# A change to a kernel

A Trainium2 kernel in raw Bass. Each change is traced through the code before it is run; then its result is given, and at the end why.

## The inputs

From the reference program:

~~~python
kernel_name = 'mk_seq_preln_d1_jaxref_r8_e315f4'
~~~

The reference program's inputs, by name, type and shape:

~~~text
L0_attn_x: float32 [1, 2048, 128]
L0_attn_W_in: float32 [576, 128]
L0_attn_dw_weight: float32 [256, 4]
L0_attn_dw_bias: float32 [256]
L0_attn_W_bc: float32 [4096, 256]
L0_attn_W_out: float32 [128, 256]
L0_attn_skip: float32 [256]
L0_attn_A_log: float32 [32, 32]
L0_attn_dt_bias: float32 [32]
L0_ffn_W1: float32 [512, 128]
L0_ffn_b1: float32 [512]
L0_ffn_W2: float32 [128, 512]
L0_ffn_b2: float32 [128]
L0_ffn_scale: float32 []
~~~

## The kernel

This version passes the check below. Parts that the changes do not touch are left out, as marked.

~~~python
from contextlib import ExitStack
import numpy as np
import concourse.bass as bass
from concourse import mybir
F32 = mybir.dt.float32
BF16 = mybir.dt.bfloat16
ALU = mybir.AluOpType
ACT = mybir.ActivationFunctionType
P = 128
T = 2048
DM = 128
DI = 256
NH = 32
NS = 32
DH = DI // NH
KC = 4
FF = 512
L = 32
TB = 256
NB = T // TB
CH = TB // L
G = NH // 4
GC = G * CH
HG = GC // 2
TT = T // P
NQ = 4
U = G * TB
LN_EPS = 1e-5
NORM_EPS = 1e-8
DT_MIN, DT_MAX, K_MAX = 1e-4, 0.1, 0.5
FG = 4
FT = T // FG
def mixer_kernel(nc, a):
    with ExitStack() as ctx:
        def sb(name, shape, dt=F32):
            return ctx.enter_context(nc.sbuf_tensor(name, shape, dt))
        def sem(name):
            return ctx.enter_context(nc.semaphore(name))
# ... lines 39 to 41 left out
        conv_w = sb("conv_w", [P, 2, KC])
        conv_b = sb("conv_b", [P, 2])
# ... lines 44 to 51 left out
        one = sb("one", [P, 1])
# ... lines 53 to 59 left out
        xt = sb("xt", [P, 2, DM])
        raw = sb("raw", [P, NQ, GC, L])
        x4b = sb("x4b", [3 * NH, TB], BF16)
        rt = sb("rt", [P, TB])
        rt_hi = sb("rt_hi", [P, TB], BF16)
        rt_mid = sb("rt_mid", [P, TB], BF16)
        rt_lo = sb("rt_lo", [P, TB], BF16)
        rt3 = sb("rt3", [3 * NH, NQ, TB], BF16)
        pd = sb("pd", [P, GC, L + 1])
        pi = sb("pi", [P, GC, L + 1])
        bt = sb("bt", [P, GC, L + 1])
        alpha = sb("alpha", [P, GC, L])
        rec_t = sb("rec_t", [P, 2, 2, HG])
        Z = sb("Z", [P, 2, GC, L + 1])
        S = sb("S", [P, 2, GC, L + 1])
        E = sb("E", [P, 2, GC, L])
        C = sb("C", [P, 2, GC, L])
        psi_end = sb("psi_end", [P, 2, 2, G, CH])
        VR = sb("VR", [P, 2, TB + KC - 1])
        V = sb("V", [P, 2, TB])
        GS = sb("GS", [P, 2, TB])
        YG = sb("YG", [P, 2, TB])
        carry = sb("carry", [P, 2, G, DH])
        st_t = sb("st_t", [P, 2, G, DH])
        st_z = sb("st_z", [P, 2, G, DH])
        st_s = sb("st_s", [P, 2, G, DH])
        vb = sb("vb", [P, 2, 2, G, 4 * DH])
        VT = YG[:, :, :].rearrange("p a (c l) -> p a c l", l=L)
        raw_flat = raw[:, :].rearrange("p q a l -> p q (a l)")
        kraw = [raw_flat[:, 0, 1024 * gh:1024 * gh + 512].rearrange("p (a m) -> p a m", m=4 * DH) for gh in range(2)]
        kin = raw_flat[:, 2, 0:1024].rearrange("p (c k g d) -> p c k g d", c=CH, k=2, g=G)
        hist = raw_flat[:, 3, 0:1024].rearrange("p (c k g d) -> p c k g d", c=CH, k=2, g=G)
        st = [carry] + [hist[:, c] for c in range(1, CH)] + [carry]
        GM = raw[:, 0]
        ub = raw[:, 1]
        ET = raw[:, 2:4]
        sq = C[:, 0].rearrange("p a b -> p (a b)").rearrange("p (k c) -> p k c", k=2)
        xT4 = raw[:, 0].rearrange("p a b -> p (a b)")
        xres = raw[:, 2].rearrange("p a b -> p (a b)")
        xsplit = [raw[:, 1].rearrange("p a b -> p (a b)").bitcast(BF16)[:, T * k:T * k + T] for k in range(2)]
        xsplit.append(raw[:, 3].rearrange("p a b -> p (a b)").bitcast(BF16)[:, 0:T])
# ... lines 101 to 114 left out
        ps = ctx.enter_context(nc.psum_tensor("ps", [P, 8, 512], F32))
        psf = ps[:, :, :].rearrange("p b c -> p (b c)")
        def slot(gh):
            return psf[:, 1024 * gh:1024 * gh + 1024]
        def slot3(gh):
            return slot(gh).rearrange("p (a l) -> p a l", l=L)
# ... lines 121 to 131 left out
        pd_ready = sem("pd_ready")
        ln_ready = sem("ln_ready")
        pi_ready = sem("pi_ready")
        newton = sem("newton")
# ... lines 136 to 141 left out
        conv_step = sem("conv_step")
        tail_ready = sem("tail_ready")
        v_ready = sem("v_ready")
        vt_ready = sem("vt_ready")
# ... lines 146 to 150 left out
        rt_step = sem("rt_step")
        rt3_ready = sem("rt3_ready")
        r_mm = sem("r_mm")
        normed = sem("normed")
        ec = sem("ec")
        ec_pool = sem("ec_pool")
        et_ready = sem("et_ready")
        psi_ready = sem("psi_ready")
        ub_zero = sem("ub_zero")
        ub_ready = sem("ub_ready")
        begun = sem("begun")
        clearing = sem("clearing")
        g_mm = sem("g_mm")
        gm_ready = sem("gm_ready")
        k_mm = sem("k_mm")
        kraw_ready = sem("kraw_ready")
        kin_ready = sem("kin_ready")
        st_step = sem("st_step")
        st_ready = sem("st_ready")
        vb_ready = sem("vb_ready")
        y_mm = sem("y_mm")
        yg_step = sem("yg_step")
# ... lines 173 to 184 left out
        REC = 2 * 2 * L
        EC = 22
        RT = 7
        PRO_XN = 2 * TT + 2 + 1
        PRO_EXP = 2 * TT + 2 + TT + 3
        PRO_PAR = PRO_EXP + 21
        PRO_SPLIT = PRO_PAR + 4
        PRO_ACT = 1 + 4 + 3 + 4
        FV_XN = 4 + TT
# ... lines 194 to 197 left out
        NLOAD = len(loads) + 7
        @block.sync
        def _(sp):
# ... lines 201 to 207 left out
            for half in range(2):
                sp.dma_start(w_bc[:, half, :], a["w_bc"][half]).then_inc(w_loaded, 16)
            xtiles = a["x"].rearrange("(b i p) d -> b p i d", i=2, p=P)
            x4_dram = a["x4"]
# ... lines 212 to 215 left out
            for k in range(3):
                if k == 0:
                    sp.wait_ge(pro, PRO_SPLIT)
                sp.dma_start(a["x4b"][NH * k:NH * k + NH, :], xsplit[k][0:NH, :]).then_inc(x4_stored, 16)
            sp.wait_ge(x4_stored, 64)
            x4b_blocks = a["x4b"].rearrange("p (b t) -> b p t", t=TB)
            def block_rows(b):
                sp.dma_start(x4[:, :], x4_blocks[b]).then_inc(x4_ready, 16)
                sp.dma_start(x4b[:, :], x4b_blocks[b]).then_inc(x4_ready, 16)
                sp.wait_ge(x_loaded, 16)
                sp.wait_ge(x1_ready, b + 1)
                sp.dma_start(xt[:, :, :], xtiles[b]).then_inc(xt_loaded, 16)
            def scale_rows(b):
                for k, part in enumerate((rt_hi, rt_mid, rt_lo)):
                    sp.wait_ge(rt_step, RT * b + (4, 6, 7)[k])
                    for q in range(NQ):
                        sp.dma_start(rt3[NH * k:NH * k + NH, q, :],
                                     part[NH * q:NH * q + NH, :]).then_inc(rt3_ready, 16)
            block_rows(0)
            scale_rows(0)
            with sp.Fori(1, NB) as b:
# ... lines 237 to 239 left out
                scale_rows(b)
            sp.wait_ge(w_mm, 8 * NB)
            sp.dma_start(w1, a["w1"]).then_inc(ffn_w, 16)
            sp.dma_start(w2, a["w2"]).then_inc(ffn_w, 16)
# ... lines 244 to 254 left out
        def _(pe):
            def d_rows(b):
                pe.wait_ge(x4_ready, 32 * b + 32)
                pe.wait_ge(normed, 8 * b)
                for gh in range(2):
                    for g4 in range(4):
                        g = 4 * gh + g4
                        mm = pe.matmul(slot(gh)[:, TB * g4:TB * g4 + TB], coef[:, P * g:P * g + P], x4[:, :],
                                       start=True, stop=True)
                    mm.then_inc(coef_mm, 1)
            def dt_rows(b):
                for gh in range(2):
                    pe.wait_ge(d_out, 2 * b + gh + 1)
                    for g4 in range(4):
                        g = 4 * gh + g4
                        mm = pe.matmul(slot(gh)[:, TB * g4:TB * g4 + TB], sel3[:, P * g:P * g + P], x4b[:, :],
                                       start=True, stop=True)
                    mm.then_inc(coef_mm, 1)
            def value_gate(b):
                pe.wait_ge(gm_ready, 8 * b)
                for k in range(2):
                    for half in range(2):
                        col = DI * k + P * half
                        mm = pe.matmul(ps[:, 6 + k, TB * half:TB * half + TB], w_in[:, col:col + P],
                                       xnT[:, bass.ts(b, TB)], start=True, stop=True)
                    mm.then_inc(val_mm, 1)
            def bc_products(b):
                def sums(k):
                    q, gh = k // 2, k % 2
                    pe.wait_ge(sq_ready, 8 * b + k + 1)
                    for g4 in range(4):
                        g = 4 * gh + g4
                        mm = pe.matmul(ps[32 * q:32 * q + 32, 4, 0:TB], band[:, 28 - 4 * g:60 - 4 * g],
                                       sq[:, k % 2, TB * g4:TB * g4 + TB], start=(g == 0), stop=(g == G - 1))
                    mm.then_inc(nrm_mm, 1)
                pe.wait_ge(v_ready, 2 * b + 2)
                pe.wait_ge(coef_used, 10 * b + 10)
                pe.wait_ge(yg_step, 3 * b)
                for k in range(8):
                    q, gh = k // 2, k % 2
                    if k >= 2:
                        pe.wait_ge(raw_ready, 8 * b + k - 1)
                    for g4 in range(4):
                        col = (q * G + 4 * gh + g4) * P
                        for half in range(2):
                            mm = pe.matmul(slot(gh)[:, TB * g4:TB * g4 + TB], w_bc[:, half, col:col + P],
                                           V[:, half, :], start=(half == 0), stop=(half == 1))
                    mm.then_inc(w_mm, 1)
                    if k >= 1:
                        sums(k - 1)
                sums(7)
            def scales(b):
                pe.wait_ge(raw_ready, 8 * b + 8)
                pe.wait_ge(rt3_ready, 192 * (b + 1))
                for k in range(8):
                    gh, q = k // 4, k % 4
                    if k >= 2:
                        pe.wait_ge(normed, 8 * b + k - 1)
                    for g4 in range(4):
                        g = 4 * gh + g4
                        mm = pe.matmul(slot(k % 2)[:, TB * g4:TB * g4 + TB], sel3[:, P * g:P * g + P], rt3[:, q, :],
                                       start=True, stop=True)
                    mm.then_inc(r_mm, 1)
            def scores(b, gh):
                pe.wait_ge(ec, EC * b + 11 * gh + 11)
                pe.wait_ge(ec_pool, 6 * b + 3 * gh + 3)
                pe.wait_ge(kraw_ready, 2 * b + gh + 1)
                if gh == 0:
                    pe.wait_ge(x1_ready, b + 1)
                    pe.wait_ge(vr_ready, b + 1)
                    pe.wait_ge(gate_ready, b + 1)
                else:
                    pe.wait_ge(gm_ready, 8 * b + 4)
                pe.sem_inc(begun, 1)
                for m in range(HG // 4):
                    for r in range(4):
                        for comp in range(2):
                            for j in range(4):
                                bank = (j + r) % 4
                                gc = HG * gh + (HG // 4) * bank + m
                                rows = slice(32 * j, 32 * j + 32)
                                mm = pe.matmul(ps[rows, 4 + bank, L * m:L * m + L], E[rows, comp, gc, :],
                                               C[rows, comp, gc, :], start=(comp == 0), stop=(comp == 1))
                mm.then_inc(g_mm, 1)
            def chunk_inputs(b, gh):
                pe.wait_ge(et_ready, 4 * b + 2 * gh + 2)
                pe.wait_ge(ub_ready, 32 * b + 16 * gh + 16)
                if gh == 0:
                    pe.wait_ge(root, b + 1)
                else:
                    pe.wait_ge(gm_ready, 8 * b + 4)
                pe.sem_inc(begun, 1)
                for c in range(CH):
                    for comp in range(2):
                        for g4 in range(4):
                            gc = (4 * gh + g4) * CH + c
                            col = 4 * DH * (2 * c + comp)
                            mm = pe.matmul(ps[32 * g4:32 * g4 + 32, 4, col:col + 4 * DH], ET[:, comp, gc, :],
                                           ub[:, gc, :], start=True, stop=True)
                mm.then_inc(k_mm, 1)
            def outputs(b):
                pe.wait_ge(gm_ready, 8 * b + 8)
                for c in range(CH):
                    pe.wait_ge(vb_ready, 32 * b + 4 * c + 5)
                    for g in range(G):
                        gc = g * CH + c
                        out = ps[32 * (g % 4):32 * (g % 4) + 32, 4, (g // 4) * TB + c * L:(g // 4) * TB + c * L + L]
                        pe.matmul(out, ub[:, gc, :], GM[:, gc, :], start=True, stop=False)
                        pe.matmul(out, vb[:, c % 2, 0, g, :], C[:, 0, gc, :], start=False, stop=False)
                        mm = pe.matmul(out, vb[:, c % 2, 1, g, :], C[:, 1, gc, :], start=False, stop=True)
                    mm.then_inc(y_mm, 1)
                pe.wait_ge(yg_step, 3 * b + 3)
                for i in range(2):
                    for half in range(2):
                        mm = pe.matmul(ps[:, 5, DM * i:DM * i + DM], YG[:, half, P * i:P * i + P], w_out[:, half, :],
                                       start=(half == 0), stop=(half == 1))
                mm.then_inc(out_mm, 1)
# ... lines 372 to 388 left out
            bc_products(0)
            scales(0)
            with pe.Fori(1, NB) as b:
                d_rows(b)
                chunk_inputs(b - 1, 0)
                scores(b - 1, 0)
                dt_rows(b)
                chunk_inputs(b - 1, 1)
                scores(b - 1, 1)
                outputs(b - 1)
                value_gate(b)
                bc_products(b)
                scales(b)
            for gh in range(2):
# ... lines 403 to 408 left out
            pe.wait_ge(lt_moved, 16)
            pe.wait_ge(x1_ready, NB + 1)
            def token(t, lo=0, n=DM, step=1):
                return lt[0:1, (t - 1) * DM + lo:(t - 1) * DM + lo + (n - 1) * step + 1:step]
# ... lines 413 to 419 left out
            def hidden(f):
                for hb in range(4):
                    pe.wait_ge(fa, f + 2)
                    pe.wait_ge(fv, FV_XN + 3)
                    k = 4 * f + hb
                    if k >= 2:
                        pe.wait_ge(h_ready, k - 1)
                    pe.matmul(ps[:, 6 + k % 2, :], w1[:, P * hb:P * hb + P], xn2T[:, FT * f:FT * f + FT],
                              start=True, stop=True).then_inc(h_mm, 1)
# ... lines 429 to 443 left out
        def _(act):
            def d_copies(b):
                for gh in range(2):
                    act.wait_ge(coef_mm, 4 * b + gh + 1)
                    if gh == 0:
                        act.wait_ge(rec_a, REC * b)
                    act.activation(bt[:, HG * gh:HG * gh + HG, 1:], slot3(gh), ACT.Copy).then_inc(d_out, 1)
            def inverse_products(b):
                act.wait_ge(pd_ready, b + 1)
                act.activation(bt[:, :, 1:], pd[:, :, 1:], ACT.Ln).then_inc(ln_ready, 1)
                act.wait_ge(ln_ready, b + 1)
                act.activation(pi[:, :, 1:], bt[:, :, 1:], ACT.Exp, scale=-1.0).then_inc(pi_ready, 1)
            def front(b):
                act.wait_ge(val_mm, 2 * b + 1)
                act.wait_ge(tail_ready, b + 1)
                act.activation(VR[:, :, KC - 1:], ps[:, 6, :].rearrange("p (h t) -> p h t", h=2),
                               ACT.Copy).then_inc(vr_ready, 1)
                act.wait_ge(val_mm, 2 * b + 2)
                act.wait_ge(yg_step, 3 * b)
                act.activation(GS[:, :, :], ps[:, 7, :].rearrange("p (h t) -> p h t", h=2),
                               ACT.Silu).then_inc(gate_ready, 1)
                act.wait_ge(conv_step, 8 * b + 8)
                for half in range(2):
                    act.activation(V[:, half, :], YG[:, half, :], ACT.Silu,
                                   bias=conv_b[:, half:half + 1]).then_inc(v_ready, 1)
                for k in range(8):
                    q, gh = k // 2, k % 2
                    act.wait_ge(w_mm, 8 * b + k + 1)
                    if k >= 2:
                        act.wait_ge(nrm_mm, 8 * b + k - 1)
                    if k == 4:
                        act.wait_ge(st_ready, 16 * b + 1)
                    act.activation(sq[:, k % 2, :], slot(gh), ACT.Square).then_inc(sq_ready, 1)
                    act.activation(raw[:, q, HG * gh:HG * gh + HG, :], slot3(gh), ACT.Copy).then_inc(raw_ready, 1)
                act.wait_ge(nrm_mm, 8 * b + 8)
                act.activation(rt[:, :], ps[:, 4, 0:TB], ACT.Sqrt).then_inc(root, 1)
            def values(b, gh):
                act.wait_ge(ub_zero, 2 * b + gh + 1)
                act.wait_ge(vt_ready, b + 1)
                for j in range(4):
                    for g4 in range(4):
                        gc = (4 * gh + g4) * CH
                        act.activation(ub[32 * j:32 * j + 32, gc:gc + CH, DH * j:DH * j + DH],
                                       VT[32 * g4:32 * g4 + 32, gh, :, DH * j:DH * j + DH],
                                       ACT.Copy).then_inc(ub_ready, 1)
            def input_copy(b, gh):
                act.wait_ge(k_mm, 2 * b + gh + 1)
                act.activation(kraw[gh], ps[:, 4, :].rearrange("p (a m) -> p a m", m=4 * DH),
                               ACT.Copy).then_inc(kraw_ready, 1)
            def input_moves(b, gh):
                act.wait_ge(kraw_ready, 2 * b + gh + 1)
                for j in range(4):
                    for g4 in range(4):
                        act.activation(kin[32 * j:32 * j + 32, :, :, 4 * gh + g4, :].rearrange("p c k d -> p (c k) d"),
                                       kraw[gh][32 * g4:32 * g4 + 32, :, DH * j:DH * j + DH],
                                       ACT.Copy).then_inc(kin_ready, 1)
            def spread_states(b):
                for c in range(CH):
                    act.wait_ge(st_ready, 16 * b + 2 * c + 1)
                    if c >= 2:
                        act.wait_ge(y_mm, 8 * b + c - 1)
                    for j in range(4):
                        rows = slice(32 * j, 32 * j + 32)
                        act.activation(vb[rows, c % 2, :, :, DH * j:DH * j + DH], st[c][rows],
                                       ACT.Copy).then_inc(vb_ready, 1)
            act.wait_ge(pro, 2 * TT + 1)
            act.activation(ln_rstd[:, :], ln_mv[:, :, 1], ACT.Sqrt).then_inc(pro_act, 1)
            for k in range(4):
                act.wait_ge(pro_pe, 4 * k + 4)
                act.activation(xnT[:, 512 * k:512 * k + 512], ps[:, k, :], ACT.Copy).then_inc(pro_act, 1)
            act.wait_ge(w_loaded, 16 * NLOAD)
            act.wait_ge(pro, PRO_EXP)
# ... lines 516 to 519 left out
            for k in range(4):
                act.activation(xT4[:, 512 * k:512 * k + 512], ps[:, k, :], ACT.Copy).then_inc(pro_act, 1)
            d_copies(0)
            inverse_products(0)
            front(0)
            values(0, 0)
            with act.Fori(1, NB) as b:
                d_copies(b)
                input_copy(b - 1, 0)
                input_moves(b - 1, 0)
                values(b - 1, 1)
                inverse_products(b)
                input_copy(b - 1, 1)
                input_moves(b - 1, 1)
                spread_states(b - 1)
                front(b)
                values(b, 0)
            input_copy(NB - 1, 0)
            input_moves(NB - 1, 0)
            values(NB - 1, 1)
            input_copy(NB - 1, 1)
            input_moves(NB - 1, 1)
            spread_states(NB - 1)
            act.wait_ge(fv, 2)
            act.activation(ln_rstd[:, :], ln_mv[:, :, 1], ACT.Sqrt).then_inc(fa, 1)
            for k in range(FG):
                act.wait_ge(fp, 4 * k + 4)
                act.activation(xn2T[:, 512 * k:512 * k + 512], ps[:, k, :], ACT.Copy).then_inc(fa, 1)
            for k in range(4 * FG):
                f, hb = k // 4, k % 4
# ... lines 550 to 552 left out
                act.activation(hT[:, f % 2, hb, :], ps[:, 6 + k % 2, :], ACT.Gelu,
                               bias=b1[:, hb:hb + 1]).then_inc(h_ready, 1)
        @block.gpsimd
        def _(pool):
            def sums(b, gh):
                r = slice(HG * gh, HG * gh + HG)
                pool.wait_ge(ec, EC * b + 11 * gh + 4)
                pool.tensor_tensor(E[:, 1, r], C[:, 0, r], E[:, 1, r], ALU.subtract).then_inc(ec_pool, 1)
                pool.wait_ge(ec, EC * b + 11 * gh + 6)
                pool.tensor_tensor(E[:, 0, r], E[:, 0, r], C[:, 1, r], ALU.subtract).then_inc(ec_pool, 1)
                pool.wait_ge(ec, EC * b + 11 * gh + 9)
                pool.tensor_tensor(C[:, 0, r], C[:, 0, r], raw[:, 0, r], ALU.add).then_inc(ec_pool, 1)
                pool.wait_ge(ec, EC * b + 11 * gh + 11)
                pool.sem_inc(clearing, 1)
                pool.memset(ub[:, r], 0.0).then_inc(ub_zero, 1)
            def states(b):
                pool.wait_ge(kin_ready, 32 * b + 32)
                pool.wait_ge(psi_ready, 2 * b + 2)
                for c in range(CH):
                    pool.wait_ge(st_ready, 16 * b + 2 * c + 1)
                    pool.tensor_tensor(st_t[:, :], st[c][:, :], kin[:, c], ALU.add).then_inc(st_step, 1)
                    pool.wait_ge(st_step, 24 * b + 3 * c + 1)
                    for i, dst in enumerate((st_z, st_s)):
                        m = psi_end[:, i, :, :, c].unsqueeze(3).broadcast_to([P, 2, G, DH])
                        pool.tensor_tensor(dst[:, :], st_t[:, :], m, ALU.mult).then_inc(st_step, 1)
                    if c == CH - 1:
                        pool.wait_ge(vb_ready, 32 * b + 5)
                    for i, src in enumerate((st_z, st_s)):
                        pool.wait_ge(st_step, 24 * b + 3 * c + 2 + i)
                        pool.tensor_tensor(st[c + 1][:, i], src[:, 0], src[:, 1], ALU.add).then_inc(st_ready, 1)
            pool.memset(bt[:, :, 0:1], 0.0).then_inc(zeroed, 1)
            pool.memset(VR[:, :, 0:KC - 1], 0.0).then_inc(zeroed, 1)
            pool.memset(carry[:, :], 0.0).then_inc(st_ready, 1)
            pool.memset(vb[:, :], 0.0).then_inc(vb_ready, 1)
            pool.memset(Z[:, 0, :, 0:1], 1.0).then_inc(zeroed, 1)
            pool.memset(Z[:, 1, :, 0:1], 0.0).then_inc(zeroed, 1)
            pool.memset(S[:, 0, :, 0:1], 0.0).then_inc(zeroed, 1)
            pool.memset(S[:, 1, :, 0:1], 1.0).then_inc(zeroed, 1)
            pool.memset(one[:, :], 1.0).then_inc(zeroed, 1)
            pool.wait_ge(zeroed, 7)
            pool.wait_ge(pro_act, PRO_ACT)
            for gh in range(2):
                sums(0, gh)
            with pool.Fori(1, NB) as b:
                states(b - 1)
                for gh in range(2):
                    sums(b, gh)
            states(NB - 1)
        @block.vector
        def _(dve):
            def coefficients(b, between):
                dve.wait_ge(d_out, 2 * b + 2)
                dve.tensor_tensor_scan(pd[:, :, :].rearrange("p a l -> p (a l)"), bt[:, :, :].rearrange("p a l -> p (a l)"),
                                       one[:, 0:1].broadcast_to([P, GC * (L + 1)]), 1.0, ALU.mult, ALU.max
                                       ).then_inc(pd_ready, 1)
                between()
                dve.wait_ge(pi_ready, b + 1)
                dve.tensor_tensor(bt[:, :, 1:], pd[:, :, 1:], pi[:, :, 1:], ALU.mult).then_inc(newton, 1)
                for g in range(G):
                    r = slice(CH * g, CH * g + CH)
                    if g % 4 == 0:
                        dve.wait_ge(coef_mm, 4 * b + 3 + g // 4)
                    dve.scalar_tensor_tensor(out=alpha[:, r], in0=slot3(g // 4)[:, CH * (g % 4):CH * (g % 4) + CH],
                                             scalar=a_ch[:, g:g + 1], in1=pd[:, r, 0:L], op0=ALU.mult,
                                             op1=ALU.mult).then_inc(coef_used, 1)
                dve.wait_ge(newton, 2 * b + 1)
                dve.scalar_tensor_tensor(out=pi[:, :, 1:], in0=bt[:, :, 1:], scalar=2.0, in1=pi[:, :, 1:],
                                         op0=ALU.subtract, op1=ALU.mult, reverse0=True).then_inc(newton, 1)
                dve.wait_ge(newton, 2 * b + 2)
                for gh in range(2):
                    r = slice(HG * gh, HG * gh + HG)
                    dve.tensor_tensor(bt[:, r, 1:], slot3(gh), pi[:, r, 1:], ALU.mult).then_inc(coef_used, 1)
            def recursion(b, between):
                dve.wait_ge(coef_used, 10 * b + 10)
                for k in range(L):
                    if k == 8:
                        between()
                    for i, (coefs, src, dst) in enumerate(((alpha[:, :, k], S[:, :, :, k], Z),
                                                           (bt[:, :, k + 1], Z[:, :, :, k + 1], S))):
                        n = 4 * k + 2 * i
                        for gh in range(2):
                            r = slice(HG * gh, HG * gh + HG)
                            if n:
                                dve.wait_ge(rec_a, REC * b + n - 2 + gh + 1)
                            m = coefs[:, r].unsqueeze(1).broadcast_to([P, 2, HG])
                            dve.tensor_tensor(rec_t[:, gh], m, src[:, :, r], ALU.mult).then_inc(rec_m, 1)
                        for gh in range(2):
                            r = slice(HG * gh, HG * gh + HG)
                            dve.wait_ge(rec_m, REC * b + n + gh + 1)
                            dve.tensor_tensor(dst[:, :, r, k + 1], dst[:, :, r, k], rec_t[:, gh],
                                              ALU.add if i else ALU.subtract).then_inc(rec_a, 1)
            def convolution(b):
                dve.wait_ge(vr_ready, b + 1)
                for half in range(2):
                    dve.tensor_scalar(YG[:, half, :], VR[:, half, 0:TB], conv_w[:, half, 0:1], None,
                                      ALU.mult).then_inc(conv_step, 1)
                for k in range(1, KC):
                    for half in range(2):
                        dve.wait_ge(conv_step, 8 * b + 2 * (k - 1) + half + 1)
                        dve.scalar_tensor_tensor(out=YG[:, half, :], in0=VR[:, half, k:k + TB],
                                                 scalar=conv_w[:, half, k:k + 1], in1=YG[:, half, :],
                                                 op0=ALU.mult, op1=ALU.add).then_inc(conv_step, 1)
                dve.wait_ge(conv_step, 8 * b + 8)
                dve.tensor_copy(VR[:, :, 0:KC - 1], VR[:, :, TB:]).then_inc(tail_ready, 1)
                dve.wait_ge(v_ready, 2 * b + 2)
                dve.transpose(VT[:, :].rearrange("p a b c -> p (a b c)"),
                              V[:, :, :].rearrange("p a b -> p (a b)")).then_inc(vt_ready, 1)
            def row_scales(b):
                dve.wait_ge(root, b + 1)
                dve.wait_ge(x4_ready, 32 * b + 32)
                n = RT * b
                dve.tensor_scalar(rt[:, :], rt[:, :], NORM_EPS, None, ALU.add).then_inc(rt_step, 1)
                dve.wait_ge(rt_step, n + 1)
                dve.reciprocal(rt[:, :], rt[:, :]).then_inc(rt_step, 1)
                dve.wait_ge(rt_step, n + 2)
                dve.tensor_tensor(rt[0:64, :], rt[0:64, :], x4[0:64, :], ALU.mult).then_inc(rt_step, 1)
                dve.wait_ge(rt_step, n + 3)
                dve.wait_ge(r_mm, 8 * b)
                dve.tensor_copy(rt_hi[:, :], rt[:, :]).then_inc(rt_step, 1)
                dve.wait_ge(rt_step, n + 4)
                dve.tensor_tensor(rt[:, :], rt[:, :], rt_hi[:, :], ALU.subtract).then_inc(rt_step, 1)
                dve.wait_ge(rt_step, n + 5)
                dve.tensor_copy(rt_mid[:, :], rt[:, :]).then_inc(rt_step, 1)
                dve.wait_ge(rt_step, n + 6)
                dve.tensor_tensor(rt_lo[:, :], rt[:, :], rt_mid[:, :], ALU.subtract).then_inc(rt_step, 1)
            def chunk_operands(b, gh):
                r = slice(HG * gh, HG * gh + HG)
                for q in range(4):
                    dve.wait_ge(r_mm, 8 * b + 4 * gh + q + 1)
                    dve.tensor_tensor(raw[:, q, r], raw[:, q, r], slot3(q % 2), ALU.mult).then_inc(normed, 1)
                n, m = EC * b + 11 * gh, 6 * b + 3 * gh
                def step(out, x, y, op=ALU.mult, after=0):
                    if after:
                        dve.wait_ge(ec, n + after)
                    dve.tensor_tensor(out, x, y, op).then_inc(ec, 1)
                bz, bx, cz, cx = (raw[:, q, r] for q in range(4))
                p, q_, s_r, s_w = Z[:, 0, r, 1:], Z[:, 1, r, 1:], S[:, 0, r], S[:, 1, r]
                if gh == 0:
                    dve.wait_ge(rec_a, REC * b + REC)
                dve.wait_ge(normed, 8 * b + 4 * gh + 4)
                step(bz, bz, pd[:, r, 0:L])
                step(cz, cz, pi[:, r, 1:])
                step(C[:, 0, r], bx, p)
                step(E[:, 1, r], bz, s_r[:, :, 0:L], after=1)
                step(C[:, 1, r], bx, q_)
                step(E[:, 0, r], bz, s_w[:, :, 0:L])
                step(raw[:, 0, r], cx, s_r[:, :, 1:], after=6)
                step(raw[:, 1, r], cx, s_w[:, :, 1:])
                dve.wait_ge(ec_pool, m + 1)
                step(C[:, 0, r], cz, p, after=2)
                dve.wait_ge(ec_pool, m + 2)
                step(C[:, 1, r], cz, q_)
                for comp in (1, 0):
                    dve.wait_ge(ec, n + 10)
                    dve.transpose(ET[:, comp, r].rearrange("p a l -> p (a l)"),
                                  E[:, comp, r].rearrange("p a l -> p (a l)")).then_inc(et_ready, 1)
                step(C[:, 1, r], C[:, 1, r], raw[:, 1, r], ALU.add, after=10)
                if gh == 1:
                    dve.wait_ge(st_ready, 16 * b + 1)
                    pe2 = psi_end[:, :].rearrange("p i k g c -> p i k (g c)")
                    dve.tensor_tensor(pe2[:, 0], Z[:, :, :, L], pi[:, :, L].unsqueeze(1).broadcast_to([P, 2, GC]),
                                      ALU.mult).then_inc(psi_ready, 1)
                    dve.tensor_copy(pe2[:, 1], S[:, :, :, L]).then_inc(psi_ready, 1)
            def mask_scores(b, gh):
                dve.wait_ge(g_mm, 2 * b + gh + 1)
                dve.wait_ge(kin_ready, 32 * b + 16 * gh + 16)
                for i in range(4):
                    gc = HG * gh + 8 * i
                    dve.tensor_tensor(GM[:, gc:gc + 8, :], ps[:, 4 + i, 0:256].rearrange("p (a l) -> p a l", l=L),
                                      causal[:, :].unsqueeze(1).broadcast_to([P, 8, L]), ALU.mult).then_inc(gm_ready, 1)
            def gated(b):
                dve.wait_ge(y_mm, 8 * b + 8)
                for half in range(2):
                    dve.scalar_tensor_tensor(out=YG[:, half, :], in0=V[:, half, :], scalar=skip[:, half:half + 1],
                                             in1=ps[:, 4, TB * half:TB * half + TB], op0=ALU.mult,
                                             op1=ALU.add).then_inc(yg_step, 1)
                dve.wait_ge(yg_step, 3 * b + 2)
                dve.tensor_tensor(YG[:, :, :], YG[:, :, :], GS[:, :, :], ALU.mult).then_inc(yg_step, 1)
                dve.wait_ge(out_mm, b + 1)
                dve.wait_ge(xt_loaded, 16 * b + 16)
                dve.tensor_tensor(xnT[:, bass.ts(b, TB)], ps[:, 5, 0:TB], xt[:, :, :].rearrange("p i d -> p (i d)"),
                                  ALU.add).then_inc(x1_ready, 1)
            count = [0]
            def link(ins):
                count[0] += 1
                ins.then_inc(pro, 1)
                dve.wait_ge(pro, count[0])
# ... lines 740 to 750 left out
            for i in range(TT):
                dve.tensor_scalar(xin[:, i, :], xin[:, i, :], ln_mv[:, i, 0:1], ln_rstd[:, i:i + 1],
                                  ALU.subtract, ALU.mult).then_inc(pro, 1)
            count[0] += TT
            dve.wait_ge(w_loaded, 16 * NLOAD)
# ... lines 756 to 797 left out
            dve.wait_ge(zeroed, 7)
            dve.tensor_copy(VR[:, :, 0:KC - 1], VR[:, :, 0:KC - 1]).then_inc(tail_ready, 1)
            dve.sem_inc(x1_ready, 1)
            coefficients(0, lambda: None)
            recursion(0, lambda: None)
            convolution(0)
            row_scales(0)
            for gh in range(2):
                chunk_operands(0, gh)
            with dve.Fori(1, NB) as b:
                coefficients(b, lambda: mask_scores(b - 1, 0))
                recursion(b, lambda: mask_scores(b - 1, 1))
                gated(b - 1)
                convolution(b)
                row_scales(b)
                for gh in range(2):
                    chunk_operands(b, gh)
            for gh in range(2):
                mask_scores(NB - 1, gh)
            gated(NB - 1)
            dve.wait_ge(x1_ready, NB + 1)
            for i in range(TT):
                ins = dve.bn_stats(ln_stats[:, i, :], x1[:, i, :])
                ins.then_inc(pro, 1)
# ... lines 822 to 824 left out
            dve.wait_ge(pro, PRO_SPLIT + 2 * TT)
            dve.tensor_scalar(ln_mv[:, :, 1], ln_mv[:, :, 1], LN_EPS, None, ALU.add).then_inc(fv, 2)
            dve.wait_ge(fa, 1)
            dve.reciprocal(ln_rstd[:, :], ln_rstd[:, :]).then_inc(fv, 2)
            dve.wait_ge(fv, 4)
            for i in range(TT):
                dve.tensor_scalar(xn2[:, i, :], x1[:, i, :], ln_mv[:, i, 0:1], ln_rstd[:, i:i + 1],
                                  ALU.subtract, ALU.mult).then_inc(fv, 1)
            dve.wait_ge(ffn_w, 16 * 5)
            dve.wait_ge(fp, TT + 1)
# ... lines 835 to 844 left out
_SHAPES = {"x": (T, DM), "w_in": (DM, 2 * DI + 2 * NH), "w_bc": (2, P, NQ * NH * NS), "w_out": (P, 2, DM),
# ... lines 846 to 848 left out
def kernel(**inputs):
# ... lines 850 to 856 left out
    def halves(v):
        return v.reshape((2, P) + v.shape[1:]).swapaxes(0, 1)
# ... lines 859 to 875 left out
    for name, shape in _SHAPES.items():
# ... lines 877 to 879 left out
        args[name] = nc.dram_tensor(f"in_{name}", shape, F32, kind="ExternalInput").ap()
    args["x4"] = nc.dram_tensor("x4_scratch", (P, T), F32, kind="Internal").ap()
    args["x4b"] = nc.dram_tensor("x4b_scratch", (3 * NH, T), BF16, kind="Internal").ap()
    args["y"] = nc.dram_tensor("out_y", (T, DM), F32, kind="ExternalOutput").ap()
# ... lines 884 to 887 left out
~~~

## The check

Each version is built for the chip and then run in the instruction-level simulator with its race detector on. The run must end, and the outputs must be finite and agree with the reference within bounds. A version can fail by a data race, a semaphore race, a deadlock, NaN or inf, wrong values, a read of memory that it has not written, or a refusal by the build. The simulator fills memory that was never written with NaN and refuses most reads of bytes that still belong to an earlier tile.

## Change 1, to the kernel above

~~~diff
--- before.py
+++ after.py
@@ -61,10 +61,8 @@
         raw = sb("raw", [P, NQ, GC, L])
         x4b = sb("x4b", [3 * NH, TB], BF16)
         rt = sb("rt", [P, TB])
-        rt_hi = sb("rt_hi", [P, TB], BF16)
-        rt_mid = sb("rt_mid", [P, TB], BF16)
-        rt_lo = sb("rt_lo", [P, TB], BF16)
-        rt3 = sb("rt3", [3 * NH, NQ, TB], BF16)
+        rt3_all = sb("rt3", [P, NQ, TB], BF16)
+        rt3 = rt3_all[0:3 * NH]
         pd = sb("pd", [P, GC, L + 1])
         pi = sb("pi", [P, GC, L + 1])
         bt = sb("bt", [P, GC, L + 1])
@@ -74,24 +72,28 @@
         S = sb("S", [P, 2, GC, L + 1])
         E = sb("E", [P, 2, GC, L])
         C = sb("C", [P, 2, GC, L])
-        psi_end = sb("psi_end", [P, 2, 2, G, CH])
         VR = sb("VR", [P, 2, TB + KC - 1])
         V = sb("V", [P, 2, TB])
         GS = sb("GS", [P, 2, TB])
         YG = sb("YG", [P, 2, TB])
         carry = sb("carry", [P, 2, G, DH])
-        st_t = sb("st_t", [P, 2, G, DH])
-        st_z = sb("st_z", [P, 2, G, DH])
-        st_s = sb("st_s", [P, 2, G, DH])
+        ub = sb("ub", [P, GC, L])
         vb = sb("vb", [P, 2, 2, G, 4 * DH])
         VT = YG[:, :, :].rearrange("p a (c l) -> p a c l", l=L)
+        psi_end = rt3_all[:, 0:2, :].rearrange("p q t -> p (q t)").bitcast(F32).rearrange(
+            "p (i k g c) -> p i k g c", i=2, k=2, g=G)
+        rt_hi = VR[:, 0, KC - 1:].bitcast(BF16)[:, 0:TB]
+        rt_mid = VR[:, 0, KC - 1:].bitcast(BF16)[:, TB:2 * TB]
+        rt_lo = VR[:, 1, KC - 1:].bitcast(BF16)[:, 0:TB]
         raw_flat = raw[:, :].rearrange("p q a l -> p q (a l)")
-        kraw = [raw_flat[:, 0, 1024 * gh:1024 * gh + 512].rearrange("p (a m) -> p a m", m=4 * DH) for gh in range(2)]
+        kraw = [raw_flat[:, 1, 512 * gh:512 * gh + 512].rearrange("p (a m) -> p a m", m=4 * DH) for gh in range(2)]
+        st_t, st_z, st_s = (raw_flat[:, 1, 1024 + 128 * i:1152 + 128 * i].rearrange(
+            "p (k g d) -> p k g d", k=2, g=G) for i in range(3))
+        conv = raw_flat[:, 1, 1408:1920].rearrange("p (h t) -> p h t", h=2)
         kin = raw_flat[:, 2, 0:1024].rearrange("p (c k g d) -> p c k g d", c=CH, k=2, g=G)
         hist = raw_flat[:, 3, 0:1024].rearrange("p (c k g d) -> p c k g d", c=CH, k=2, g=G)
         st = [carry] + [hist[:, c] for c in range(1, CH)] + [carry]
         GM = raw[:, 0]
-        ub = raw[:, 1]
         ET = raw[:, 2:4]
         sq = C[:, 0].rearrange("p a b -> p (a b)").rearrange("p (k c) -> p k c", k=2)
         xT4 = raw[:, 0].rearrange("p a b -> p (a b)")
@@ -159,7 +161,6 @@
         ub_zero = sem("ub_zero")
         ub_ready = sem("ub_ready")
         begun = sem("begun")
-        clearing = sem("clearing")
         g_mm = sem("g_mm")
         gm_ready = sem("gm_ready")
         k_mm = sem("k_mm")
@@ -226,6 +227,7 @@
                 sp.wait_ge(x1_ready, b + 1)
                 sp.dma_start(xt[:, :, :], xtiles[b]).then_inc(xt_loaded, 16)
             def scale_rows(b):
+                sp.wait_ge(st_ready, 16 * b + 1)
                 for k, part in enumerate((rt_hi, rt_mid, rt_lo)):
                     sp.wait_ge(rt_step, RT * b + (4, 6, 7)[k])
                     for q in range(NQ):
@@ -338,7 +340,7 @@
                 mm.then_inc(g_mm, 1)
             def chunk_inputs(b, gh):
                 pe.wait_ge(et_ready, 4 * b + 2 * gh + 2)
-                pe.wait_ge(ub_ready, 32 * b + 16 * gh + 16)
+                pe.wait_ge(ub_ready, 32 * b + 32)
                 if gh == 0:
                     pe.wait_ge(root, b + 1)
                 else:
@@ -389,14 +391,14 @@
             bc_products(0)
             scales(0)
             with pe.Fori(1, NB) as b:
+                chunk_inputs(b - 1, 0)
                 d_rows(b)
-                chunk_inputs(b - 1, 0)
                 scores(b - 1, 0)
+                chunk_inputs(b - 1, 1)
                 dt_rows(b)
-                chunk_inputs(b - 1, 1)
                 scores(b - 1, 1)
+                value_gate(b)
                 outputs(b - 1)
-                value_gate(b)
                 bc_products(b)
                 scales(b)
             for gh in range(2):
@@ -453,41 +455,44 @@
                 act.activation(bt[:, :, 1:], pd[:, :, 1:], ACT.Ln).then_inc(ln_ready, 1)
                 act.wait_ge(ln_ready, b + 1)
                 act.activation(pi[:, :, 1:], bt[:, :, 1:], ACT.Exp, scale=-1.0).then_inc(pi_ready, 1)
+            def values(b, gh, j):
+                if gh == 0 and j == 0:
+                    act.wait_ge(ub_zero, 1)
+                    act.wait_ge(vt_ready, b + 1)
+                for g4 in range(4):
+                    gc = (4 * gh + g4) * CH
+                    act.activation(ub[32 * j:32 * j + 32, gc:gc + CH, DH * j:DH * j + DH],
+                                   VT[32 * g4:32 * g4 + 32, gh, :, DH * j:DH * j + DH],
+                                   ACT.Copy).then_inc(ub_ready, 1)
             def front(b):
                 act.wait_ge(val_mm, 2 * b + 1)
+                act.wait_ge(rt3_ready, 192 * b)
                 act.wait_ge(tail_ready, b + 1)
                 act.activation(VR[:, :, KC - 1:], ps[:, 6, :].rearrange("p (h t) -> p h t", h=2),
                                ACT.Copy).then_inc(vr_ready, 1)
+                act.wait_ge(conv_step, 8 * b + 8)
+                act.wait_ge(yg_step, 3 * b)
+                for half in range(2):
+                    act.activation(V[:, half, :], conv[:, half, :], ACT.Silu,
+                                   bias=conv_b[:, half:half + 1]).then_inc(v_ready, 1)
                 act.wait_ge(val_mm, 2 * b + 2)
-                act.wait_ge(yg_step, 3 * b)
                 act.activation(GS[:, :, :], ps[:, 7, :].rearrange("p (h t) -> p h t", h=2),
                                ACT.Silu).then_inc(gate_ready, 1)
-                act.wait_ge(conv_step, 8 * b + 8)
-                for half in range(2):
-                    act.activation(V[:, half, :], YG[:, half, :], ACT.Silu,
-                                   bias=conv_b[:, half:half + 1]).then_inc(v_ready, 1)
                 for k in range(8):
                     q, gh = k // 2, k % 2
                     act.wait_ge(w_mm, 8 * b + k + 1)
                     if k >= 2:
                         act.wait_ge(nrm_mm, 8 * b + k - 1)
-                    if k == 4:
+                    if k == 2:
                         act.wait_ge(st_ready, 16 * b + 1)
                     act.activation(sq[:, k % 2, :], slot(gh), ACT.Square).then_inc(sq_ready, 1)
                     act.activation(raw[:, q, HG * gh:HG * gh + HG, :], slot3(gh), ACT.Copy).then_inc(raw_ready, 1)
+                    values(b, k // 4, k % 4)
                 act.wait_ge(nrm_mm, 8 * b + 8)
                 act.activation(rt[:, :], ps[:, 4, 0:TB], ACT.Sqrt).then_inc(root, 1)
-            def values(b, gh):
-                act.wait_ge(ub_zero, 2 * b + gh + 1)
-                act.wait_ge(vt_ready, b + 1)
-                for j in range(4):
-                    for g4 in range(4):
-                        gc = (4 * gh + g4) * CH
-                        act.activation(ub[32 * j:32 * j + 32, gc:gc + CH, DH * j:DH * j + DH],
-                                       VT[32 * g4:32 * g4 + 32, gh, :, DH * j:DH * j + DH],
-                                       ACT.Copy).then_inc(ub_ready, 1)
             def input_copy(b, gh):
                 act.wait_ge(k_mm, 2 * b + gh + 1)
+                act.wait_ge(ec, EC * b + 11 * gh + 11)
                 act.activation(kraw[gh], ps[:, 4, :].rearrange("p (a m) -> p a m", m=4 * DH),
                                ACT.Copy).then_inc(kraw_ready, 1)
             def input_moves(b, gh):
@@ -522,23 +527,17 @@
             d_copies(0)
             inverse_products(0)
             front(0)
-            values(0, 0)
             with act.Fori(1, NB) as b:
-                d_copies(b)
                 input_copy(b - 1, 0)
                 input_moves(b - 1, 0)
-                values(b - 1, 1)
+                d_copies(b)
+                input_copy(b - 1, 1)
                 inverse_products(b)
-                input_copy(b - 1, 1)
-                input_moves(b - 1, 1)
                 spread_states(b - 1)
                 front(b)
-                values(b, 0)
             input_copy(NB - 1, 0)
             input_moves(NB - 1, 0)
-            values(NB - 1, 1)
             input_copy(NB - 1, 1)
-            input_moves(NB - 1, 1)
             spread_states(NB - 1)
             act.wait_ge(fv, 2)
             act.activation(ln_rstd[:, :], ln_mv[:, :, 1], ACT.Sqrt).then_inc(fa, 1)
@@ -562,9 +561,6 @@
                 pool.tensor_tensor(E[:, 0, r], E[:, 0, r], C[:, 1, r], ALU.subtract).then_inc(ec_pool, 1)
                 pool.wait_ge(ec, EC * b + 11 * gh + 9)
                 pool.tensor_tensor(C[:, 0, r], C[:, 0, r], raw[:, 0, r], ALU.add).then_inc(ec_pool, 1)
-                pool.wait_ge(ec, EC * b + 11 * gh + 11)
-                pool.sem_inc(clearing, 1)
-                pool.memset(ub[:, r], 0.0).then_inc(ub_zero, 1)
             def states(b):
                 pool.wait_ge(kin_ready, 32 * b + 32)
                 pool.wait_ge(psi_ready, 2 * b + 2)
@@ -580,6 +576,7 @@
                     for i, src in enumerate((st_z, st_s)):
                         pool.wait_ge(st_step, 24 * b + 3 * c + 2 + i)
                         pool.tensor_tensor(st[c + 1][:, i], src[:, 0], src[:, 1], ALU.add).then_inc(st_ready, 1)
+            pool.memset(ub[:, :, :], 0.0).then_inc(ub_zero, 1)
             pool.memset(bt[:, :, 0:1], 0.0).then_inc(zeroed, 1)
             pool.memset(VR[:, :, 0:KC - 1], 0.0).then_inc(zeroed, 1)
             pool.memset(carry[:, :], 0.0).then_inc(st_ready, 1)
@@ -600,14 +597,18 @@
             states(NB - 1)
         @block.vector
         def _(dve):
-            def coefficients(b, between):
+            def input_moves(b):
+                dve.wait_ge(kraw_ready, 2 * b + 2)
+                for j in range(4):
+                    for g4 in range(4):
+                        dve.tensor_copy(kin[32 * j:32 * j + 32, :, :, 4 + g4, :].rearrange("p c k d -> p (c k) d"),
+                                        kraw[1][32 * g4:32 * g4 + 32, :, DH * j:DH * j + DH]).then_inc(kin_ready, 1)
+            def coefficients(b, moves=lambda b: None):
                 dve.wait_ge(d_out, 2 * b + 2)
                 dve.tensor_tensor_scan(pd[:, :, :].rearrange("p a l -> p (a l)"), bt[:, :, :].rearrange("p a l -> p (a l)"),
                                        one[:, 0:1].broadcast_to([P, GC * (L + 1)]), 1.0, ALU.mult, ALU.max
                                        ).then_inc(pd_ready, 1)
-                between()
-                dve.wait_ge(pi_ready, b + 1)
-                dve.tensor_tensor(bt[:, :, 1:], pd[:, :, 1:], pi[:, :, 1:], ALU.mult).then_inc(newton, 1)
+                dve.wait_ge(pd_ready, b + 1)
                 for g in range(G):
                     r = slice(CH * g, CH * g + CH)
                     if g % 4 == 0:
@@ -615,6 +616,9 @@
                     dve.scalar_tensor_tensor(out=alpha[:, r], in0=slot3(g // 4)[:, CH * (g % 4):CH * (g % 4) + CH],
                                              scalar=a_ch[:, g:g + 1], in1=pd[:, r, 0:L], op0=ALU.mult,
                                              op1=ALU.mult).then_inc(coef_used, 1)
+                moves(b)
+                dve.wait_ge(pi_ready, b + 1)
+                dve.tensor_tensor(bt[:, :, 1:], pd[:, :, 1:], pi[:, :, 1:], ALU.mult).then_inc(newton, 1)
                 dve.wait_ge(newton, 2 * b + 1)
                 dve.scalar_tensor_tensor(out=pi[:, :, 1:], in0=bt[:, :, 1:], scalar=2.0, in1=pi[:, :, 1:],
                                          op0=ALU.subtract, op1=ALU.mult, reverse0=True).then_inc(newton, 1)
@@ -625,8 +629,8 @@
             def recursion(b, between):
                 dve.wait_ge(coef_used, 10 * b + 10)
                 for k in range(L):
-                    if k == 8:
-                        between()
+                    if k in between:
+                        between[k](b)
                     for i, (coefs, src, dst) in enumerate(((alpha[:, :, k], S[:, :, :, k], Z),
                                                            (bt[:, :, k + 1], Z[:, :, :, k + 1], S))):
                         n = 4 * k + 2 * i
@@ -644,16 +648,17 @@
             def convolution(b):
                 dve.wait_ge(vr_ready, b + 1)
                 for half in range(2):
-                    dve.tensor_scalar(YG[:, half, :], VR[:, half, 0:TB], conv_w[:, half, 0:1], None,
+                    dve.tensor_scalar(conv[:, half, :], VR[:, half, 0:TB], conv_w[:, half, 0:1], None,
                                       ALU.mult).then_inc(conv_step, 1)
                 for k in range(1, KC):
                     for half in range(2):
                         dve.wait_ge(conv_step, 8 * b + 2 * (k - 1) + half + 1)
-                        dve.scalar_tensor_tensor(out=YG[:, half, :], in0=VR[:, half, k:k + TB],
-                                                 scalar=conv_w[:, half, k:k + 1], in1=YG[:, half, :],
+                        dve.scalar_tensor_tensor(out=conv[:, half, :], in0=VR[:, half, k:k + TB],
+                                                 scalar=conv_w[:, half, k:k + 1], in1=conv[:, half, :],
                                                  op0=ALU.mult, op1=ALU.add).then_inc(conv_step, 1)
                 dve.wait_ge(conv_step, 8 * b + 8)
                 dve.tensor_copy(VR[:, :, 0:KC - 1], VR[:, :, TB:]).then_inc(tail_ready, 1)
+            def turn_values(b):
                 dve.wait_ge(v_ready, 2 * b + 2)
                 dve.transpose(VT[:, :].rearrange("p a b c -> p (a b c)"),
                               V[:, :, :].rearrange("p a b -> p (a b)")).then_inc(vt_ready, 1)
@@ -667,14 +672,14 @@
                 dve.wait_ge(rt_step, n + 2)
                 dve.tensor_tensor(rt[0:64, :], rt[0:64, :], x4[0:64, :], ALU.mult).then_inc(rt_step, 1)
                 dve.wait_ge(rt_step, n + 3)
-                dve.wait_ge(r_mm, 8 * b)
-                dve.tensor_copy(rt_hi[:, :], rt[:, :]).then_inc(rt_step, 1)
+                dve.wait_ge(tail_ready, b + 2)
+                dve.tensor_copy(rt_hi, rt[:, :]).then_inc(rt_step, 1)
                 dve.wait_ge(rt_step, n + 4)
-                dve.tensor_tensor(rt[:, :], rt[:, :], rt_hi[:, :], ALU.subtract).then_inc(rt_step, 1)
+                dve.tensor_tensor(rt[:, :], rt[:, :], rt_hi, ALU.subtract).then_inc(rt_step, 1)
                 dve.wait_ge(rt_step, n + 5)
-                dve.tensor_copy(rt_mid[:, :], rt[:, :]).then_inc(rt_step, 1)
+                dve.tensor_copy(rt_mid, rt[:, :]).then_inc(rt_step, 1)
                 dve.wait_ge(rt_step, n + 6)
-                dve.tensor_tensor(rt_lo[:, :], rt[:, :], rt_mid[:, :], ALU.subtract).then_inc(rt_step, 1)
+                dve.tensor_tensor(rt_lo, rt[:, :], rt_mid, ALU.subtract).then_inc(rt_step, 1)
             def chunk_operands(b, gh):
                 r = slice(HG * gh, HG * gh + HG)
                 for q in range(4):
@@ -715,7 +720,6 @@
                     dve.tensor_copy(pe2[:, 1], S[:, :, :, L]).then_inc(psi_ready, 1)
             def mask_scores(b, gh):
                 dve.wait_ge(g_mm, 2 * b + gh + 1)
-                dve.wait_ge(kin_ready, 32 * b + 16 * gh + 16)
                 for i in range(4):
                     gc = HG * gh + 8 * i
                     dve.tensor_tensor(GM[:, gc:gc + 8, :], ps[:, 4 + i, 0:256].rearrange("p (a l) -> p a l", l=L),
@@ -728,6 +732,7 @@
                                              op1=ALU.add).then_inc(yg_step, 1)
                 dve.wait_ge(yg_step, 3 * b + 2)
                 dve.tensor_tensor(YG[:, :, :], YG[:, :, :], GS[:, :, :], ALU.mult).then_inc(yg_step, 1)
+            def residual(b):
                 dve.wait_ge(out_mm, b + 1)
                 dve.wait_ge(xt_loaded, 16 * b + 16)
                 dve.tensor_tensor(xnT[:, bass.ts(b, TB)], ps[:, 5, 0:TB], xt[:, :, :].rearrange("p i d -> p (i d)"),
@@ -798,23 +803,25 @@
             dve.wait_ge(zeroed, 7)
             dve.tensor_copy(VR[:, :, 0:KC - 1], VR[:, :, 0:KC - 1]).then_inc(tail_ready, 1)
             dve.sem_inc(x1_ready, 1)
-            coefficients(0, lambda: None)
-            recursion(0, lambda: None)
-            convolution(0)
+            own = {9: convolution, 18: turn_values}
+            last = {0: lambda b: mask_scores(b - 1, 1), 12: lambda b: gated(b - 1), 15: lambda b: residual(b - 1)}
+            coefficients(0)
+            recursion(0, own)
             row_scales(0)
             for gh in range(2):
                 chunk_operands(0, gh)
             with dve.Fori(1, NB) as b:
-                coefficients(b, lambda: mask_scores(b - 1, 0))
-                recursion(b, lambda: mask_scores(b - 1, 1))
-                gated(b - 1)
-                convolution(b)
+                mask_scores(b - 1, 0)
+                coefficients(b, lambda b: input_moves(b - 1))
+                recursion(b, {**own, **last})
                 row_scales(b)
                 for gh in range(2):
                     chunk_operands(b, gh)
-            for gh in range(2):
-                mask_scores(NB - 1, gh)
+            mask_scores(NB - 1, 0)
+            input_moves(NB - 1)
+            mask_scores(NB - 1, 1)
             gated(NB - 1)
+            residual(NB - 1)
             dve.wait_ge(x1_ready, NB + 1)
             for i in range(TT):
                 ins = dve.bn_stats(ln_stats[:, i, :], x1[:, i, :])
~~~

### Trace

1. Diff in order:
- `rt_hi`, `rt_mid` and `rt_lo` move into `VR`; `rt3_all` takes 128 partitions, and `psi_end` aliases its q=0,1.
- `ub` gets its own 8192 bytes. `kraw`, `st_t/z/s` and `conv` move into raw q1.
- `clearing` goes. `scale_rows` adds a `st_ready` wait; `chunk_inputs` waits for `32 * b + 32`.
- The PE loop is reordered. `values` moves into `front`; V, GS and their waits are reordered; `input_copy` waits on `ec`.
- ACT drops `input_moves(.,1)` and DVE takes it. Pool clears `ub` once.
- DVE computes alpha before Newton, places hooks at k=0, 9, 12, 15, 18, splits out `turn_values` and `residual`, and drops the `kin_ready` wait in `mask_scores` and the `r_mm` wait in `row_scales`.

2. Shapes. Raw q1 holds 64*32 = 2048 fp32. kraw is 0:512 and 512:1024, st_* is 1024:1408, and conv is 1408:1920, all disjoint. `psi_end` has 2*2*8*8 = 256 fp32 = 512 bf16 = two rt3 rows of 256. `VR[:, 0, 3:]` is 256 fp32 = 512 bf16, so hi is 0:256 and mid is 256:512; lo is in half 1. The starts are at bytes 12 and 1048, aligned for both dtypes.

3. Does kraw overwrite raw q1 while chunk operands need it? Both kraws lie in gh=0's half (0:1024), last read by the eleventh `ec` step. `act.wait_ge(ec, EC * b + 11 * gh + 11)` gives 11 for gh=0. Then st_* lies in gh=1's half; Pool waits for `kin_ready` 32b+32, which needs kraw[1], which waited for ec 22b+22. Ordered.

4. Does conv collide? Convolution(b) runs at k=9 of recursion(b), after DVE's own chunk operands of b-1 and their later waits. Pool may still be in states(b-1), but touches only 1024:1408. ACT reads conv for V, and raw q1 is next written at front k=2, after w_mm, which needed v_ready. At k=2 `act.wait_ge(st_ready, 16 * b + 1)` covers st_* and, through kin_ready, kraw's readers; the count is 1 + 16 per block. For b=0 raw q1 held xsplit, read by DMAs; SP waits `x4_stored` 64 before loading x4, PE waits x4_ready 32, and DVE's d_out wait follows. Closed.

5. VR aliases. `row_scales` waits `tail_ready, b + 2`; the count is 1 initially plus one per block, so the convolution and tail copy of block b are complete. hi/mid/lo start beyond the three tail columns. The next front writes VR after `rt3_ready, 192 * b`: 12 DMAs of 16 per block, so every DMA of b-1 has landed. The last of them waited rt_step 7, which also follows DVE's reads of hi and mid. The full multiple is the meaningful completion value by the Trainium skill's page on DMA.

6. The removed wait `r_mm, 8 * b` also protected rt3 from new DMA writes. Now SP waits st_ready 16b+1: states(b-1) done, which waited psi_ready 2b, which DVE issued after `r_mm` 8b. It covers both PE reads of rt3 and Pool reads of psi_end. In the other direction, psi_end(b) is written after r_mm 8b+8. For b=0 the wait is 1, met by the carry memset.

7. `ub`. It is cleared once, and only diagonal blocks are rewritten, so off-diagonal zeros survive. values(b, 0, 0) follows w_mm 8b+1, issued on PE after outputs(b-1); the Trainium skill's TensorE page says matmuls complete in program order, so old reads are over. Sixteen copies per gh across four calls give 32 per block, and `chunk_inputs` waits 32b+32. VT is rewritten at k=18, after residual at k=15 waited out_mm b; gated(b) rewrites YG after y_mm, behind ub_ready.

8. Deadlock, trip b=1. PE: chunk_inputs(0,0) needs et_ready 2, ub_ready 32, root 1. ACT copies it. PE d_rows(1) needs normed 8; scores(0,0) needs kraw_ready 1. DVE masks gm to 4. PE chunk_inputs(0,1) runs; dt_rows(1) needs d_out 3 and 4. ACT's d_copies(1) precedes input_copy(0,1). DVE scans, computes alpha on coef_mm 7 and 8, then moves on kraw_ready 2. ACT inverts after that copy. At k=0 DVE masks scores(0,1), gm 8. PE value_gate(1) runs, then outputs(0). Pool has kin_ready 32 and ACT spreads. Front's VR needs val_mm 3, rt3_ready 192, tail_ready 2. DVE convolves at 9, gates at 12 (yg_step 3), residual at 15. ACT's V waits yg_step 3, satisfied before DVE asks for v_ready at 18. No cycle. A middle trip (b=4) has V wait 12 after four gated calls, likewise consistent.

9. Is `kin_ready`, raised by ACT and DVE, ambiguous? Pool waits for 32b+32. ACT's next sixteen need chunk_inputs(b+1,0), hence et_ready of b+1, behind DVE's moves of b. Only the intended increments meet it. The dropped wait in mask_scores guarded kraw in raw q0, no longer there; Pool's read of raw q0 is behind `ec_pool`, awaited by scores.

10. PSUM. value_gate writes banks 6 and 7 after gm_ready 8b. Outputs use bank 4 after the same event. GS reads bank 7 later than before; scores(b,0) still waits gate_ready. Bank 5 stays guarded by x1_ready b+1. V and GS are rewritten only after yg_step 3b. In chunk_inputs before d_rows, bank 4 is guarded by root. No two engines share a bank.

11. Early alpha reads pd after the new `pd_ready` wait. Scan, Ln and Newton keep their waits. DVE `input_moves` has one SBUF input, starts at multiples of 32, and (c k) merges at step 64. Hook lambdas receive b, and the b-1 shifts are right.

12. Tail: masks 0, moves, mask 1, gated, residual match ACT's copies; PE's tail is partly hidden. No printed line still uses `clearing`.

13. Space grows by 8192 less 1536, 1024 and 1536 bytes, so 4096. The declarations at 39 to 59 are left out, so the total cannot be formed. Aliases at 101 to 114 are also hidden.

14. The riskiest new access is rt3's DMA into psi_end's bytes; `sp.wait_ge(st_ready, 16 * b + 1)` closes it, with r_mm 8b+8 for the reverse. No printed line shows a fault, and a pass is expected, with the remaining doubt on space and hidden aliases.

Verdict before the run: it passes the check (chance of passing: 80 in 100).

### Result

The version passed the check.

## Why change 1 passed

A near version failed with a data race:

~~~text
RaceCondition: Serialization hazard (Pool instruction with Q7 core 2 reading SBUF partitions 32-47 then Pool instruction with Q7 core 0 reading SBUF partitions 32-47): the earlier instruction is Pool instruction #21 and engine Pool is only synchronized with Pool instructions through #20 when the current instruction issues; two Q7 cores both reading, or both writing, the same 16 SBUF partitions at the same time can corrupt data and hang the Pool engine (seen on trn2 hardware). Make the Pool engine wait for the earlier instruction's completion before it issues the current one.
Earlier instruction:
[cut]
~~~

From that version to this one (the hunks that bear on the fault; one other is left out):

~~~diff
--- before.py
+++ after.py
@@ -564,11 +563,4 @@
                 pool.tensor_tensor(C[:, 0, r], C[:, 0, r], raw[:, 0, r], ALU.add).then_inc(ec_pool, 1)
             def states(b):
-                pool.wait_ge(kraw_ready, 2 * b + 2)
-                pool.wait_ge(et_ready, 4 * b + 4)
-                pool.sem_inc(moving, 1)
-                for j in range(4):
-                    for g4 in range(4):
-                        pool.tensor_copy(kin[32 * j:32 * j + 32, :, :, 4 + g4, :].rearrange("p c k d -> p (c k) d"),
-                                         kraw[1][32 * g4:32 * g4 + 32, :, DH * j:DH * j + DH]).then_inc(kin_ready, 1)
                 pool.wait_ge(kin_ready, 32 * b + 32)
                 pool.wait_ge(psi_ready, 2 * b + 2)
@@ -606,5 +598,11 @@
         @block.vector
         def _(dve):
-            def coefficients(b):
+            def input_moves(b):
+                dve.wait_ge(kraw_ready, 2 * b + 2)
+                for j in range(4):
+                    for g4 in range(4):
+                        dve.tensor_copy(kin[32 * j:32 * j + 32, :, :, 4 + g4, :].rearrange("p c k d -> p (c k) d"),
+                                        kraw[1][32 * g4:32 * g4 + 32, :, DH * j:DH * j + DH]).then_inc(kin_ready, 1)
+            def coefficients(b, moves=lambda b: None):
                 dve.wait_ge(d_out, 2 * b + 2)
                 dve.tensor_tensor_scan(pd[:, :, :].rearrange("p a l -> p (a l)"), bt[:, :, :].rearrange("p a l -> p (a l)"),
@@ -619,4 +617,5 @@
                                              scalar=a_ch[:, g:g + 1], in1=pd[:, r, 0:L], op0=ALU.mult,
                                              op1=ALU.mult).then_inc(coef_used, 1)
+                moves(b)
                 dve.wait_ge(pi_ready, b + 1)
                 dve.tensor_tensor(bt[:, :, 1:], pd[:, :, 1:], pi[:, :, 1:], ALU.mult).then_inc(newton, 1)
@@ -814,11 +813,12 @@
             with dve.Fori(1, NB) as b:
                 mask_scores(b - 1, 0)
-                coefficients(b)
+                coefficients(b, lambda b: input_moves(b - 1))
                 recursion(b, {**own, **last})
                 row_scales(b)
                 for gh in range(2):
                     chunk_operands(b, gh)
-            for gh in range(2):
-                mask_scores(NB - 1, gh)
+            mask_scores(NB - 1, 0)
+            input_moves(NB - 1)
+            mask_scores(NB - 1, 1)
             gated(NB - 1)
             residual(NB - 1)
~~~

The easiest place to break is the transfer of `kraw[1]` into `kin`, which changes partition quadrant. It holds because the change puts it on the Vector engine: `dve.tensor_copy(kin[32 * j:32 * j + 32, ...], kraw[1][32 * g4:32 * g4 + 32, ...])`. Every printed Pool operand then spans all 128 partitions from 0, so a given Q7 core always serves the same 16 partitions.

The near version issued these copies on Pool. Cores are counted from the operand's start partition (settled fact), so a source starting at 32 gives partitions 32-47 to core 0, while a full-width operand gives them to core 2. That is the message's pair. The earlier instruction is likely the last `sums` add of gh=1, `C[:, 0, r], C[:, 0, r], raw[:, 0, r]`, and the later one the first copy with g4=1; the message does not name them.

The waits in front did not complete that add. `et_ready` 4b+4 rests on `ec` 22b+21, which needs `ec_pool` only up to 6b+5; `kraw_ready` 2b+2 rests on `ec` 22b+22, which also needs `ec_pool` only up to 6b+5. The add is 6b+6.

The deciding rule comes from the message: Pool must wait for completion before another core reads the same 16 partitions. The Trainium skill's GPSIMD page adds that consecutive Pool instructions are no barrier between cores.

The trace in hindsight. The forecast was right. Step 11 came nearest, checking the moved copies' legality on the Vector engine, and step 9 ordered their increments. Neither counted Q7 cores against start partitions, so the risk shown by the near run was not closed by reasoning.

Step 10 is false in "No two engines share a bank": PE writes bank 4, and ACT reads it in `input_copy` and DVE in `gated`; waits such as `k_mm` and `y_mm` separate the accesses.

Steps 2, 7, 8 and 13 recount correctly: 256 fp32 for `psi_end`, 32 value copies per block, `yg_step` 12 at b=4, and 8192 - 4096 = 4096 bytes net. Steps 12 and 13 left open the PE tail, the hidden aliases and the space total; the pass settles these for the build and simulator only. A chip run: not run.

To carry over. When copies between 32-partition groups change engine, check on Pool which Q7 core serves each operand's partitions, counted from its start, and whether a completion wait separates them from earlier full-width Pool instructions.
